# FFN up-projection pass: forming the gate-times-up product on the vector engine with a fused multiply-and-reduce

A Trainium2 kernel in raw Bass, reviewed for correctness before it was run.

## The reference

~~~python
import numpy as np
import jax
import jax.numpy as jnp
def _softmax(x, axis=-1):
    return jax.nn.softmax(x, axis=axis)
def _gelu(x):
    return jax.nn.gelu(x, approximate=True)
def _silu(x):
    return jax.nn.silu(x)
def _sigmoid(x):
    return jax.nn.sigmoid(x)
def _layernorm(x, axis=-1, eps=1e-05):
    m = jnp.mean(x, axis=axis, keepdims=True)
    v = jnp.var(x, axis=axis, keepdims=True)
    return (x - m) / jnp.sqrt(v + eps)
def _scatter_add(tgt, idx, src, axis=0):
    return tgt.at[idx].add(src)
def _segment_sum(src, seg, n):
    return jax.ops.segment_sum(src, seg, n)
kernel_name = 'mk_decoder_postln_d1_seqx_r2_952c42'
def setup_inputs(seed: int=0):
    np.random.seed(seed)
    _w = jnp.asarray
    def _rec_inputs():
        import jax
        import jax.numpy as jnp
        _rk = jax.random.key(seed)
        x = -0.000125 + 0.9999 * jax.random.normal(jax.random.fold_in(_rk, 1), (16, 512, 512), jnp.float32)
        _lenS = 512 - jax.random.randint(jax.random.fold_in(_rk, 7), (16,), 0, max(1, 512 // 4) + 1, jnp.int32)
        _lenS2 = 512 - jax.random.randint(jax.random.fold_in(_rk, 8), (16,), 0, max(1, 512 // 4) + 1, jnp.int32)
        _ctx_1024P = jax.random.normal(jax.random.fold_in(_rk, 11), (16, 16, 512), jnp.float32)
        _ctx_1024c = jax.random.dirichlet(jax.random.fold_in(_rk, 511), 0.3 * jnp.ones((16,), jnp.float32), (16, 512))
        _ctx_1024t = jnp.einsum('bsk,bkd->bsd', _ctx_1024c, _ctx_1024P)
        _ctx_1024t = _ctx_1024t * jax.lax.rsqrt(jnp.mean(jnp.square(_ctx_1024t)) + 1e-12) * 0.953939
        ctx_1024 = -1.52775e-05 + 0.999936 * (_ctx_1024t + 0.3 * jax.random.normal(jax.random.fold_in(_rk, 611), (16, 512, 512), jnp.float32))
        return (x, ctx_1024)
    x, ctx_1024 = _rec_inputs()
    def _L0_attn_setup():
        import jax, jax.numpy as jnp
        import numpy as np
        _SCAN_CHUNK = 32
        def _causal_decay_scan(x, decay, init):
            B, H, T, D = x.shape
            C = min(_SCAN_CHUNK, T)
            assert T % C == 0
            nC = T // C
            log_decay = jnp.log(jnp.clip(decay.astype(jnp.float32), 1e-08, None))
            c_idx = jnp.arange(C, dtype=jnp.float32)
            log_p = log_decay[..., None] * c_idx.reshape(1, 1, C, 1)
            p = jnp.exp(log_p)
            inv_p = jnp.exp(-log_p)
            init_p = jnp.exp(log_decay[..., None] * (c_idx + 1.0).reshape(1, 1, C, 1))
            xc = x.reshape(B, H, nC, C, D).transpose(2, 0, 1, 3, 4).astype(jnp.float32)
            def step(state, chunk):
                cs = jnp.cumsum(chunk * inv_p, axis=2)
                out = cs * p + state[:, :, None, :] * init_p
                return (out[:, :, -1, :], out)
            _, outs = jax.lax.scan(step, init.astype(jnp.float32), xc)
            return outs.transpose(1, 2, 0, 3, 4).reshape(B, H, T, D).astype(x.dtype)
        def _phi(x):
            return jax.nn.elu(x) + 1.0
        key = jax.random.key(seed)
        ks = jax.random.split(key, 5)
        B, T, hidden, H = (4, 2048, 512, 16)
        s = 1.0 / np.sqrt(hidden)
        x = jax.random.normal(ks[0], (B, T, hidden), dtype=jnp.float32)
        Wqkv = jax.random.normal(ks[1], (3 * hidden, hidden), dtype=jnp.float32) * s
        Wout = jax.random.normal(ks[2], (hidden, hidden), dtype=jnp.float32) * s
        Wgate = jax.random.normal(ks[3], (hidden, hidden), dtype=jnp.float32) * s
        bgate = jnp.zeros((hidden,), dtype=jnp.float32)
        logit = float(np.log(0.95 / 0.05))
        decay_param = jnp.full((H,), logit, dtype=jnp.float32)
        return {'x': x, 'Wqkv': Wqkv, 'Wout': Wout, 'Wgate': Wgate, 'bgate': bgate, 'decay_param': decay_param}
    _L0_attn_all = _L0_attn_setup()
    _L0_attn_in = {k: v for k, v in _L0_attn_all.items() if k in ('Wqkv', 'Wout', 'Wgate', 'bgate', 'decay_param')}
    del _L0_attn_all
    def _L0_xattn_setup():
        import jax, jax.numpy as jnp
        import numpy as np
        DECAY = 0.9
        key = jax.random.key(seed)
        k1, k2, k3 = jax.random.split(key, 3)
        B, S, D = (8, 2048, 512)
        q = jax.random.normal(k1, (B, S, D), dtype=jnp.float32)
        k = jax.random.normal(k2, (B, S, D), dtype=jnp.float32)
        v = jax.random.normal(k3, (B, S, D), dtype=jnp.float32)
        return {'q': q, 'k': k, 'v': v}
    _L0_xattn_all = _L0_xattn_setup()
    _L0_xattn_in = {k: v for k, v in _L0_xattn_all.items() if k in ()}
    del _L0_xattn_all
    def _L0_ffn_setup():
        import jax, jax.numpy as jnp
        import numpy as np
        BLOCK = 32
        W_BITS = 4
        ACT_BITS = 16
        def act_qdq(x):
            qmax = 2.0 ** (ACT_BITS - 1) - 1.0
            scale = jnp.maximum(jnp.max(jnp.abs(x)) / qmax, 1e-12)
            return jnp.clip(jnp.round(x / scale), -qmax - 1.0, qmax) * scale
        def fixed_qdq_u16(x):
            scale = 1.0 / 65536.0
            return jnp.clip(jnp.round(x / scale), 0.0, 65535.0) * scale
        def lpbq_dequant(w):
            O, I = w.shape
            qmax = 2.0 ** (W_BITS - 1) - 1.0
            wb = w.reshape(O, I // BLOCK, BLOCK)
            s = jnp.maximum(jnp.max(jnp.abs(wb), axis=-1, keepdims=True) / qmax, 1e-12)
            wq = jnp.clip(jnp.round(wb / s), -qmax - 1.0, qmax) * s
            return wq.reshape(O, I)
        key = jax.random.key(seed)
        k1, k2, k3, k4 = jax.random.split(key, 4)
        B, S, H, I = (2, 2048, 512, 1536)
        x = jax.random.normal(k1, (B, S, H), jnp.float32)
        w_gate = jax.random.normal(k2, (I, H), jnp.float32) * 0.02
        w_up = jax.random.normal(k3, (I, H), jnp.float32) * 0.02
        w_down = jax.random.normal(k4, (H, I), jnp.float32) * 0.02
        return {'x': x, 'w_gate': w_gate, 'w_up': w_up, 'w_down': w_down}
    _L0_ffn_all = _L0_ffn_setup()
    _L0_ffn_in = {k: v for k, v in _L0_ffn_all.items() if k in ('w_gate', 'w_up', 'w_down')}
    del _L0_ffn_all
    return {'x': x, 'ctx_1024': ctx_1024, 'L0_attn_Wqkv': _L0_attn_in['Wqkv'], 'L0_attn_Wout': _L0_attn_in['Wout'], 'L0_attn_Wgate': _L0_attn_in['Wgate'], 'L0_attn_bgate': _L0_attn_in['bgate'], 'L0_attn_decay_param': _L0_attn_in['decay_param'], 'L0_ffn_w_gate': _L0_ffn_in['w_gate'], 'L0_ffn_w_up': _L0_ffn_in['w_up'], 'L0_ffn_w_down': _L0_ffn_in['w_down']}
def reference(x, ctx_1024, L0_attn_Wqkv, L0_attn_Wout, L0_attn_Wgate, L0_attn_bgate, L0_attn_decay_param, L0_ffn_w_gate, L0_ffn_w_up, L0_ffn_w_down):
    import jax
    import jax.numpy as jnp
    def _L0_attn_ref(x, Wqkv, Wout, Wgate, bgate, decay_param):
        import jax, jax.numpy as jnp
        import numpy as np
        _SCAN_CHUNK = 32
        def _causal_decay_scan(x, decay, init):
            B, H, T, D = x.shape
            C = min(_SCAN_CHUNK, T)
            assert T % C == 0
            nC = T // C
            log_decay = jnp.log(jnp.clip(decay.astype(jnp.float32), 1e-08, None))
            c_idx = jnp.arange(C, dtype=jnp.float32)
            log_p = log_decay[..., None] * c_idx.reshape(1, 1, C, 1)
            p = jnp.exp(log_p)
            inv_p = jnp.exp(-log_p)
            init_p = jnp.exp(log_decay[..., None] * (c_idx + 1.0).reshape(1, 1, C, 1))
            xc = x.reshape(B, H, nC, C, D).transpose(2, 0, 1, 3, 4).astype(jnp.float32)
            def step(state, chunk):
                cs = jnp.cumsum(chunk * inv_p, axis=2)
                out = cs * p + state[:, :, None, :] * init_p
                return (out[:, :, -1, :], out)
            _, outs = jax.lax.scan(step, init.astype(jnp.float32), xc)
            return outs.transpose(1, 2, 0, 3, 4).reshape(B, H, T, D).astype(x.dtype)
        def _phi(x):
            return jax.nn.elu(x) + 1.0
        B, T, hidden = x.shape
        H = decay_param.shape[0]
        D = hidden // H
        qkv = x @ Wqkv.T
        q, k, v = jnp.split(qkv, 3, axis=-1)
        q = q.reshape(B, T, H, D).transpose(0, 2, 1, 3)
        k = k.reshape(B, T, H, D).transpose(0, 2, 1, 3)
        v = v.reshape(B, T, H, D).transpose(0, 2, 1, 3)
        q = _phi(q)
        k = _phi(k)
        decay = jax.nn.sigmoid(decay_param).reshape(1, H, 1)
        kv_init = jnp.zeros((B, H, D), dtype=x.dtype)
        ksum_init = jnp.zeros((B, H, D), dtype=x.dtype)
        running_kv = _causal_decay_scan(k * v, decay, kv_init)
        running_ksum = _causal_decay_scan(k, decay, ksum_init)
        den = jnp.clip(jnp.sum(q * running_ksum, axis=-1, keepdims=True), 1e-06, None)
        out = q * running_kv / den
        v_direct = v.transpose(0, 2, 1, 3).reshape(B, T, hidden)
        out = out.transpose(0, 2, 1, 3).reshape(B, T, hidden)
        g = jax.nn.sigmoid(out @ Wgate.T + bgate)
        out = g * out + (1.0 - g) * v_direct
        return out @ Wout.T
    def _L0_xattn_ref(q, k, v):
        import jax, jax.numpy as jnp
        import numpy as np
        DECAY = 0.9
        kv = jnp.swapaxes(k * v, 0, 1)
        def step(r, kv_t):
            r = DECAY * r + kv_t
            return (r, r)
        r0 = jnp.zeros(q.shape[:1] + q.shape[2:], dtype=q.dtype)
        _, rs = jax.lax.scan(step, r0, kv)
        return q * jnp.swapaxes(rs, 0, 1)
    def _L0_ffn_ref(x, w_gate, w_up, w_down):
        import jax, jax.numpy as jnp
        import numpy as np
        BLOCK = 32
        W_BITS = 4
        ACT_BITS = 16
        def act_qdq(x):
            qmax = 2.0 ** (ACT_BITS - 1) - 1.0
            scale = jnp.maximum(jnp.max(jnp.abs(x)) / qmax, 1e-12)
            return jnp.clip(jnp.round(x / scale), -qmax - 1.0, qmax) * scale
        def fixed_qdq_u16(x):
            scale = 1.0 / 65536.0
            return jnp.clip(jnp.round(x / scale), 0.0, 65535.0) * scale
        def lpbq_dequant(w):
            O, I = w.shape
            qmax = 2.0 ** (W_BITS - 1) - 1.0
            wb = w.reshape(O, I // BLOCK, BLOCK)
            s = jnp.maximum(jnp.max(jnp.abs(wb), axis=-1, keepdims=True) / qmax, 1e-12)
            wq = jnp.clip(jnp.round(wb / s), -qmax - 1.0, qmax) * s
            return wq.reshape(O, I)
        x = act_qdq(x)
        up = act_qdq(x @ lpbq_dequant(w_up).T)
        gate = act_qdq(x @ lpbq_dequant(w_gate).T)
        sig = fixed_qdq_u16(jax.nn.sigmoid(gate))
        gate = act_qdq(gate * sig)
        o = act_qdq(gate * up)
        return o @ lpbq_dequant(w_down).T
    x = _layernorm(x + _L0_attn_ref(x, L0_attn_Wqkv, L0_attn_Wout, L0_attn_Wgate, L0_attn_bgate, L0_attn_decay_param), axis=-1)
    x = _layernorm(x + _L0_xattn_ref(x, ctx_1024, ctx_1024), axis=-1)
    x = _layernorm(x + _L0_ffn_ref(x, L0_ffn_w_gate, L0_ffn_w_up, L0_ffn_w_down), axis=-1)
    return x
_drawn_inputs = setup_inputs
def setup_inputs(seed=0):
    import zlib
    import numpy as np
    out = dict(_drawn_inputs(seed))
    spreads = {'L0_attn_bgate': (0.0, 0.356), 'L0_attn_decay_param': (2.944438934326172, 0.6)}
    factors = {'L0_attn_Wgate': 23.084}
    for name, (base, spread) in spreads.items():
        noise = np.random.default_rng([zlib.crc32(name.encode()), seed]).standard_normal(out[name].shape)
        drawn = base * np.exp(spread * noise) if base else spread * noise
        out[name] = jnp.asarray(drawn.astype(out[name].dtype))
    for name, factor in factors.items():
        out[name] = (out[name] * factor).astype(out[name].dtype)
    return out
~~~

## The kernel before

This version passed the check below.

Parts that the change does not touch are left out, as marked.

~~~python
import math
import numpy as np
import concourse.bass as bass
from concourse import mybir
from contextlib import ExitStack
F32 = mybir.dt.float32
F32R = mybir.dt.float32r
I16 = mybir.dt.int16
U16 = mybir.dt.uint16
ALU = mybir.AluOpType
ACT = mybir.ActivationFunctionType
AX = mybir.AxisListType
P = 128
NB, T, HID = 16, 512, 512
NH = 16
INNER = 1536
KC = HID // P
TT = T // P
MT = INNER // P
QB = 32
NQB = T // QB
WG = 4
NWG = 3 * MT // WG
XDECAY = 0.9
LN_EPS = 1e-5
QMAX16 = 32767.0
QMAX4 = 7.0
TINY = 1e-12
MAGIC = 1.5 * 2.0 ** 23
SIG_STEP = 2.0 ** -16
SIG_MAGIC = MAGIC * SIG_STEP
# ... lines 32 to 47 left out
def phase_semaphore(nc, used, name):
    handle = nc.alloc_semaphore(name)
    used.append(handle)
    return handle
def prepare_weights(nc, w_attn, w_ffn, w_ffn_t, wah, wal):
    NA = 5
    AR = 3
    with ExitStack() as ctx:
        used = []
        ctx.callback(lambda: (nc.clear_and_free_semaphores(used), nc.all_engine_barrier()))
        def sb(name, shape, dt=F32):
            return ctx.enter_context(nc.sbuf_tensor(name, shape, dt))
        def sem(name):
            return phase_semaphore(nc, used, name)
# ... lines 62 to 70 left out
        turned = [ctx.enter_context(nc.psum_tensor(f"w_turned{i}", [P, WG, T], F32)) for i in range(2)]
# ... lines 72 to 84 left out
        with nc.Block() as block:
# ... lines 86 to 127 left out
            def _(dve):
# ... lines 129 to 132 left out
                def scales(g, u, k):
# ... lines 134 to 136 left out
                    dve.tensor_reduce(blk_max[:, u], blocks(w_raw[:, u]), AX.X,
                                      ALU.max, apply_absolute_value=True).then_inc(max_ready, 1)
                    dve.wait_ge(max_ready, g + 1)
                    dve.tensor_scalar(blk_scale[:, u], blk_max[:, u], 1.0 / QMAX4, TINY,
                                      ALU.mult, ALU.max).then_inc(scale_ready, 1)
                    dve.wait_ge(scale_ready, g + 1)
                    dve.reciprocal(blk_inv[:, u], blk_scale[:, u]).then_inc(inv_ready, 1)
# ... lines 144 to 203 left out
def attention_phase(nc, xT, x, ctx_in, b_gate, decay_in, wah, wal, x2_dram, amax_x2):
    with ExitStack() as ctx:
        used = []
        ctx.callback(lambda: (nc.clear_and_free_semaphores(used), nc.all_engine_barrier()))
        def sb(name, shape, dt=F32):
            return ctx.enter_context(nc.sbuf_tensor(name, shape, dt))
        def sem(name):
            return phase_semaphore(nc, used, name)
# ... lines 212 to 251 left out
        qk_ps = [ctx.enter_context(nc.psum_tensor(f"qk_ps{i}", [P, 2, T], F32)) for i in range(2)]
        v_ps = [ctx.enter_context(nc.psum_tensor(f"v_ps{i}", [P, T], F32)) for i in range(2)]
        mix_ps = [ctx.enter_context(nc.psum_tensor(f"mix_ps{i}", [P, T], F32)) for i in range(2)]
# ... lines 255 to 283 left out
        NPOOL = 16
        with nc.Block() as block:
# ... lines 286 to 318 left out
            def _(pool):
# ... lines 320 to 327 left out
                D = HID // NH
# ... lines 329 to 432 left out
            def _(dve):
# ... lines 434 to 437 left out
                dve.wait_ge(const_dve, 2)
                dve.tensor_scalar(decay[:], decay[:], 1e-8, None, ALU.max).then_inc(const_dve, 1)
                dve.wait_ge(const_pool, NPOOL)
                dve.tensor_tensor_scan(stripf, c09[:, 0:1].to_broadcast([P, T]), stripf, 0.0,
# ... lines 442 to 453 left out
                def front_scans(b, c, par, between=None):
                    n = KC * b + c
                    sl = c % 2
                    dve.wait_ge(e_ready, n + 1)
                    dve.scalar_tensor_tensor(phi[:, sl], qk_ps[sl][:], 0.0, phi[:, sl], ALU.max, ALU.add).then_inc(phi_ready, 1)
                    dve.wait_ge(phi_ready, n + 1)
                    wait(dve, den_ready, b)
# ... lines 461 to 497 left out
                def reciprocals(b):
                    dve.wait_ge(den_ready, b + 1)
                    dve.tensor_scalar(den_rec[:], den_bank, 1e-6, None, ALU.max).then_inc(den_clipped, 1)
                    dve.wait_ge(den_clipped, b + 1)
                    dve.reciprocal(den_rec[:], den_rec[:]).then_inc(rec_ready, 1)
# ... lines 503 to 526 left out
                def largest(s):
                    dve.wait_ge(norm_ready[1], TT * s)
                    dve.tensor_reduce(amax_step[:], xrow[:].rearrange("p j c -> p (j c)"), AX.X, ALU.max,
                                      apply_absolute_value=True).then_inc(amax_step_ready, 1)
                    dve.wait_ge(amax_step_ready, s)
                    dve.tensor_tensor(amax_x2[:], amax_x2[:], amax_step[:], ALU.max).then_inc(amax_taken, 1)
                    dve.wait_ge(amax_taken, s)
                def step(s, par, front, back, nxt, due=True):
# ... lines 535 to 717 left out
NCH = NB * 3
CH = 4 * T
QUICK = 2
GM = 4
NG = MT // GM
NS = 2 * NB
def quantizer(dve, scale, inv, amax, sem, count):
    dve.tensor_scalar(scale, amax, 1.0 / QMAX16, TINY, ALU.mult, ALU.max).then_inc(sem, 1)
    dve.wait_ge(sem, count + 1)
    dve.reciprocal(inv, scale).then_inc(sem, 1)
    dve.wait_ge(sem, count + 2)
    return count + 2
def ffn_phase(nc, x2_dram, w_ffn_t, q_dram, up_dram, gate_dram, gs_dram, amax_x2, out):
    SILU_SURE = 0.28
    with ExitStack() as ctx:
        used = []
        ctx.callback(lambda: (nc.clear_and_free_semaphores(used), nc.all_engine_barrier()))
        def sb(name, shape, dt=F32):
            return ctx.enter_context(nc.sbuf_tensor(name, shape, dt))
        def sem(name):
            return phase_semaphore(nc, used, name)
# ... lines 739 to 741 left out
        raw = sb("ff_raw", [P, 3, CH])
        group = sb("ff_group", [P, 3, CH])
        q16 = sb("ff_q16", [P, 2, KC, T], I16)
        hi = sb("ff_hi", [P, 2, KC, T], F32R)
        lo = sb("ff_lo", [P, 2, KC, T], F32R)
        g16 = sb("ff_g16", [P, 2, CH], I16)
        sr16 = sb("ff_sr16", [P, 2, CH], U16)
        gs16 = sb("ff_gs16", [P, 3, CH], I16)
        prod = sb("ff_prod", [P, 2, CH])
        cand_g = sb("ff_cand_g", [P, QUICK, T], I16)
        cand_u = sb("ff_cand_u", [P, QUICK, T], I16)
        ident = sb("ff_ident", [P, P])
        gate_max = sb("ff_gate_max", [P, 2, NCH])
        up_max = sb("ff_up_max", [P, NCH])
        cell_max = sb("ff_cell_max", [P, NCH * GM])
        gate_top = sb("ff_gate_top", [P, 2])
# ... lines 758 to 779 left out
        x2 = raw
        up16, o16, x2_res = g16, sr16, group
        banks = [ctx.enter_context(nc.psum_tensor(f"ff_ps{i}", [P, T], F32)) for i in range(8)]
        turn_ps, out_ps = banks[0:2], banks[2:8]
# ... lines 784 to 798 left out
        g16_ready, sig_ready, sr_ready, gs_ready = sem("ff_g16_ready"), sem("ff_sig_ready"), sem("ff_sr_ready"), sem("ff_gs_ready")
        up_max_ready, prod_ready, cell_ready = sem("ff_up_max_ready"), sem("ff_prod_ready"), sem("ff_cell_ready")
        sc, packed_ready, all_ready, decided = sem("ff_sc"), sem("ff_packed_ready"), sem("ff_all_ready"), sem("ff_decided")
        cand_in, cand_ready, cand_prod, o_max_part, o_reduced = (
# ... lines 803 to 825 left out
        with nc.Block() as block:
            @block.sync
            def _(sp):
# ... lines 829 to 842 left out
                def gate_step(b, par, ahead, loads=True):
                    for g in range(NG):
                        sp.wait_ge(evacuated, GM * (NG * b + g + 1))
                        sp.dma_start(gate_dram[NG * b + g], group[:, g]).then_inc(stored[g], 16)
                        if g == 1 and ahead:
                            store_q(b + 1, 1 - par)
# ... lines 849 to 852 left out
                def up_step(b, par, ahead):
                    if ahead:
                        load_q(b + 1, 1 - par, 16 * (NB // 2))
                    for g in range(NG):
# ... lines 857 to 860 left out
                        sp.wait_ge(gs_ready, t + 1)
                        sp.dma_start(gs_dram[b, g], gs16[:, g]).then_inc(gs_stored[g], 16)
                        sp.wait_ge(evacuated, GM * (NG * (NB + b) + g + 1))
                        sp.dma_start(up_dram[t], group[:, g]).then_inc(stored[g], 16)
                load_x2(0, 0)
                load_weights(0)
# ... lines 867 to 901 left out
                def load_gs(b, g):
                    sp.dma_start(gs16[:, g], gs_dram[b, g]).then_inc(d_gs_in[g], 16)
                every = all_needed(sp)
                with sp.If(every > 0):
                    sp.dma_start(group[:, 0], gate_dram[0]).then_inc(a_in, 16)
                    with sp.Fori(0, NCH - 1) as t:
                        sp.wait_ge(a_gs, t + 1)
                        sp.dma_start(group[:, 0], gate_dram[t + 1]).then_inc(a_in, 16)
                    sp.wait_ge(gs_again, 1)
                    sp.dma_start(group[:, 0], gate_dram[0]).then_inc(b_in, 16)
                    sp.dma_start(group[:, 1], up_dram[0]).then_inc(b_in, 16)
                    with sp.Fori(0, NCH - 1) as t:
                        sp.wait_ge(b_gs, t + 1)
                        sp.dma_start(gs_chunks[t], gs16[:, 0]).then_inc(b_stored, 16)
                        sp.wait_ge(b_taken, t + 2)
                        sp.dma_start(group[:, 0], gate_dram[t + 1]).then_inc(b_in, 16)
                        sp.dma_start(group[:, 1], up_dram[t + 1]).then_inc(b_in, 16)
                    sp.wait_ge(b_gs, NCH)
                    sp.dma_start(gs_chunks[NCH - 1], gs16[:, 0]).then_inc(b_stored, 16)
                    sp.wait_ge(b_stored, 16 * NCH)
                    sp.wait_ge(b_taken, NCH + 1)
                    for g in range(NG):
                        load_gs(0, g)
                with sp.Else():
                    cells = [sp.value_load(best_at[0:1, n:n + 1], min_val=0, max_val=NCH * GM - 1) for n in range(QUICK)]
                    for n in range(QUICK):
                        chunk = nc.s_assert_within(cells[n] >> 2, 0, NCH - 1, skip_runtime_bounds_check_because=(
                            "a cell below NCH * GM shifted by two is below NCH"))
                        cols = bass.ds((cells[n] & 3) * T, T)
                        sp.dma_start(cand_g[:, n], gs_chunks[chunk, :, cols]).then_inc(cand_in, 16)
                        sp.dma_start(prod[:, 0, n * T:(n + 1) * T], up_dram[chunk, :, cols]).then_inc(cand_in, 16)
                    sp.wait_ge(cell_ready, NCH)
                    for g in range(NG):
# ... lines 935 to 957 left out
            def _(pool):
                pool.memset(ident[:], 0.0).then_inc(consts, 1)
                pool.memset(mhalf[:], -0.5).then_inc(consts, 1)
                pool.partition_all_reduce(amax_x2[:], amax_x2[:], P, bass.bass_isa.ReduceOp.max).then_inc(amax_all, 1)
                pool.wait_ge(consts, 2)
                pool.affine_select(out=ident[:], in_=ident[:], compare_op=ALU.not_equal, fill=1.0,
                                   base=0, pattern=[[-1, P]], channel_multiplier=1).then_inc(consts, 1)
                pool.wait_ge(gate_top_ready, 2)
                pool.partition_all_reduce(gate_top_all[:], gate_top[:], P, bass.bass_isa.ReduceOp.max).then_inc(gate_top_known, 1)
                def round_sigmoid(b, par, g, first=False):
                    t = NG * b + g
# ... lines 969 to 986 left out
                pool.wait_ge(packed_ready, 2)
                pool.partition_all_reduce(packed_all[:], packed[:], P, bass.bass_isa.ReduceOp.max).then_inc(all_ready, 1)
                every = all_needed(pool)
                with pool.If(every > 0):
                    pool.wait_ge(gs_max_part, 1)
                    pool.partition_all_reduce(amax_gs[:], amax_gs[:], P, bass.bass_isa.ReduceOp.max).then_inc(gs_reduced, 1)
                with pool.Else():
                    pool.memset(part_max[:], 0.0).then_inc(gs_reduced, 1)
# ... lines 995 to 1005 left out
                pool.wait_ge(o_max_part, 1)
                pool.partition_all_reduce(amax_o[:], amax_o[:], P, bass.bass_isa.ReduceOp.max).then_inc(o_reduced, 1)
                round_up(0, 0, 0, True)
                round_up(0, 0, 1, True)
# ... lines 1010 to 1021 left out
            def _(act):
# ... lines 1023 to 1039 left out
                def evacuate(s, par, g, tiles):
                    for m in tiles:
                        n = MT * s + GM * g + m
                        act.wait_ge(out_ready, n + 1)
                        act.activation(group[:, g, m * T:(m + 1) * T], out_ps[(GM * g + m) % 6][:], ACT.Copy,
                                       scale=s_x).then_inc(evacuated, 1)
                def gate_step(b, par, ahead, first=False):
# ... lines 1047 to 1053 left out
                        if g == 1 and ahead:
                            quantize(b + 1, 1 - par)
                def gate_chunk_16(b, par, g, first=False):
                    t = NG * b + g
                    act.wait_ge(raw_in[g], 16 * (b + 1))
                    if not (first and g < 2):
                        act.wait_ge(gs_ready, t - 1)
                    act.activation(g16[:, (NG * par + g) % 2], raw[:, g], ACT.Copy, scale=inv_g).then_inc(g16_ready, 1)
                def gate_chunk_sigmoid(b, par, g):
                    t = NG * b + g
                    act.wait_ge(g16_ready, t + 1)
                    act.activation(raw[:, g], g16[:, (NG * par + g) % 2], ACT.Sigmoid, scale=s_g).then_inc(sig_ready, 1)
                def up_step(b, par, ahead, first=False):
                    for g in range(NG):
                        nb, npar, ng = (b, par, g + 1) if g < NG - 1 else (b + 1, 1 - par, 0)
                        more = g < NG - 1 or ahead
                        act.wait_ge(stored[g], 16 * (NB + b))
                        if first:
                            act.wait_ge(gate_max_ready, 2 * (NG * (NB - 1) + g) + 2)
                        else:
                            act.wait_ge(up_max_ready, NG * (b - 1) + g + 1)
                            act.wait_ge(prod_ready, NG * (b - 1) + g + 1)
                        evacuate(NB + b, par, g, (0, 1))
                        if more:
                            gate_chunk_16(nb, npar, ng, first and ng > 0)
                        evacuate(NB + b, par, g, (2,))
                        if more:
                            gate_chunk_sigmoid(nb, npar, ng)
                        evacuate(NB + b, par, g, (3,))
                        if first and g < NG - 1:
                            weights_high(NG + g + 1)
                        if not ahead:
                            weights_high(2 * NG + g)
                        if g == 1 and ahead:
                            high(b + 1, 1 - par)
                weights_high(0)
                act.wait_ge(scale_ready, 2)
                quantize(0, 0)
                gate_step(0, 0, True, True)
                gate_step(1, 1, True)
                with act.Fori(1, (NB - 2) // 2) as i:
                    for u in range(2):
                        gate_step(2 * i + u, u, True)
                gate_step(NB - 2, 0, True)
                act.wait_ge(stored[0], 16 * (NB - 1))
                act.wait_ge(gate_max_ready, 2 * (NG * (NB - 2)) + 2)
                evacuate(NB - 1, 1, 0, range(GM))
                weights_high(NG)
                act.wait_ge(stored[1], 16 * (NB - 1))
                act.wait_ge(gate_max_ready, 2 * (NG * (NB - 2) + 1) + 2)
                evacuate(NB - 1, 1, 1, range(GM))
                high(0, 0)
                act.wait_ge(stored[2], 16 * (NB - 1))
                act.wait_ge(gate_max_ready, 2 * (NG * (NB - 2) + 2) + 2)
                evacuate(NB - 1, 1, 2, range(GM))
                act.wait_ge(top_ready, 1)
                act.activation(top_sig[:], top16[:, 0:1], ACT.Sigmoid, scale=s_g).then_inc(top_sig_ready, 1)
                gate_chunk_16(0, 0, 0, True)
                gate_chunk_sigmoid(0, 0, 0)
                up_step(0, 0, True, True)
                with act.Fori(0, (NB - 2) // 2) as i:
                    for u in range(2):
                        up_step(2 * i + 1 + u, (1 + u) % 2, True)
                up_step(NB - 1, 1, False)
                every = all_needed(act)
                with act.If(every > 0):
                    def gate_again(inc16, incsig, ready16, k, src):
                        act.activation(g16[:, 0], src, ACT.Copy, scale=inv_g).then_inc(inc16, 1)
                        act.wait_ge(ready16, k)
                        act.activation(src, g16[:, 0], ACT.Sigmoid, scale=s_g).then_inc(incsig, 1)
                    with act.Fori(0, NCH) as t:
                        act.wait_ge(a_in, 16 * t + 16)
                        gate_again(a_g16, a_sig, a_g16, t + 1, group[:, 0])
                    act.wait_ge(gs_again, 1)
                    with act.Fori(0, NCH) as t:
                        act.wait_ge(b_in, 32 * t + 32)
                        act.activation(g16[:, 1], group[:, 1], ACT.Copy, scale=inv_u).then_inc(b_u16, 1)
                        gate_again(b_g16, b_sig, b_g16, t + 1, group[:, 0])
                with act.Else():
                    act.wait_ge(cand_in, 32 * QUICK)
                    act.activation(cand_u[:].rearrange("p n t -> p (n t)"), prod[:, 0, 0:QUICK * T], ACT.Copy,
                                   scale=inv_u).then_inc(cand_ready, 1)
                def normalise(b, par):
                    act.wait_ge(nmr_ready, b + 1)
                    for j in range(TT):
                        cols = slice(j * HID, (j + 1) * HID)
                        act.activation(x2_res[:, par, cols], x2_res[:, par, cols], ACT.Identity, scale=rstd[:, j:j + 1],
                                       bias=nmr[:, j:j + 1]).then_inc(norm_ready, 1)
                    act.wait_ge(norm_ready, TT * (b + 1))
                    act.dma_start(out[b], x2_res[:, par]).then_inc(d_stored[par], 16)
                def oh_chunk(b, par, g):
                    t = NG * b + g
                    act.wait_ge(o16_ready, t + 1)
                    if not (isinstance(b, int) and b == 0 and g < 2):
                        act.wait_ge(part_used, TT * (t - 1))
                    sl = (NG * par + g) % 2
                    act.activation(flat(hi[:, sl]), o16[:, sl].bitcast(I16), ACT.Copy).then_inc(oh_ready, 1)
                def down_step(b, par, back):
                    oh_chunk(b, par, 0)
                    if back:
                        normalise(b - 2, par)
                    oh_chunk(b, par, 1)
                    oh_chunk(b, par, 2)
                down_step(0, 0, False)
                down_step(1, 1, False)
                with act.Fori(1, NB // 2) as i:
                    for u in range(2):
                        down_step(2 * i + u, u, True)
                normalise(NB - 2, 0)
                normalise(NB - 1, 1)
            @block.vector
            def _(dve):
                def weights_low(i):
                    dve.wait_ge(wh_ready, i + 1)
                    dve.tensor_tensor(group_of(wl, i), w_stage[:, i % 2], group_of(wh, i).bitcast(F32),
                                      ALU.subtract).then_inc(wl_ready, 1)
                def low(s, par):
                    for c in range(KC):
                        dve.wait_ge(hi_ready, KC * s + c + 1)
                        dve.tensor_tensor(lo[:, par, c], q16[:, par, c], hi[:, par, c].bitcast(F32),
                                          ALU.subtract).then_inc(lo_ready, 1)
                def gate_step(b, par, ahead, first=False):
                    for g in range(NG):
                        t = NG * b + g
                        if g == 2 and ahead:
                            low(b + 1, 1 - par)
                        if first and g > 0:
                            weights_low(g)
                        dve.wait_ge(evacuated, GM * (t + 1))
                        dve.tensor_reduce(gate_max[:, 0, bass.ds(t, 1)], group[:, g], AX.X, ALU.max).then_inc(gate_max_ready, 1)
                        dve.tensor_reduce(gate_max[:, 1, bass.ds(t, 1)], group[:, g], AX.X, ALU.min, negate=True).then_inc(gate_max_ready, 1)
                def gated(b, par, g):
                    t = NG * b + g
                    sl = (NG * par + g) % 2
                    dve.wait_ge(sr_ready, t + 1)
                    if not (isinstance(b, int) and b == 0):
                        dve.wait_ge(gs_stored[g], 16 * b)
                    dve.scalar_tensor_tensor(gs16[:, g], sr16[:, sl], gs_factor, g16[:, sl], ALU.mult, ALU.mult).then_inc(gs_ready, 1)
                def up_step(b, par, ahead, first=False):
                    for g in range(NG):
                        t = NG * b + g
                        nb, npar, ng = (b, par, g + 1) if g < NG - 1 else (b + 1, 1 - par, 0)
                        if g == 2 and ahead:
                            low(NB + b + 1, 1 - par)
                        if first and g > 0:
                            weights_low(NG + g)
                        dve.wait_ge(evacuated, GM * (NG * (NB + b) + g + 1))
                        dve.tensor_reduce(up_max[:, bass.ds(t, 1)], group[:, g], AX.X, ALU.max,
                                          apply_absolute_value=True).then_inc(up_max_ready, 1)
                        dve.wait_ge(gs_ready, t + 1)
                        dve.tensor_tensor(prod[:, 0], gs16[:, g], group[:, g], ALU.mult).then_inc(prod_ready, 1)
                        dve.wait_ge(prod_ready, t + 1)
                        dve.tensor_reduce(cell_max[:, bass.ds(GM * t, GM)], prod[:, 0].rearrange("p (m t) -> p m t", t=T), AX.X,
                                          ALU.max, apply_absolute_value=True).then_inc(cell_ready, 1)
                        if g < NG - 1 or ahead:
                            gated(nb, npar, ng)
                        if not ahead and g < NG - 1:
                            weights_low(2 * NG + g)
                dve.wait_ge(amax_all, 1)
                dve.tensor_scalar(s_x, amax_x2[:], 1.0 / QMAX16, TINY, ALU.mult, ALU.max).then_inc(scale_ready, 1)
                dve.wait_ge(scale_ready, 1)
                dve.reciprocal(inv_x, s_x).then_inc(scale_ready, 1)
                dve.wait_ge(scale_ready, 2)
                weights_low(0)
                low(0, 0)
                gate_step(0, 0, True, True)
                with dve.Fori(0, (NB - 2) // 2) as i:
                    for u in range(2):
                        gate_step(2 * i + 1 + u, (1 + u) % 2, True)
                gate_step(NB - 1, 1, False)
                dve.wait_ge(gate_max_ready, 2 * NCH)
                for n in range(2):
                    dve.tensor_reduce(gate_top[:, n:n + 1], gate_max[:, n], AX.X, ALU.max).then_inc(gate_top_ready, 1)
                weights_low(NG)
                low(NB, 0)
                dve.wait_ge(gate_top_known, 1)
                dve.tensor_tensor(gmag[:], gate_top_all[:, 0:1], gate_top_all[:, 1:2], ALU.max).then_inc(sc, 1)
                dve.wait_ge(sc, 1)
                n = quantizer(dve, s_g, inv_g, gmag[:], sc, 1)
                dve.tensor_scalar(top16[:, 0:1], gate_top_all[:, 0:1], inv_g, 0.0, ALU.mult, ALU.add).then_inc(top_ready, 1)
                dve.tensor_scalar(tmp[:, 3:4], s_g, SIG_STEP, None, ALU.mult).then_inc(sc, 1)
                dve.wait_ge(top_sig_ready, 1)
                dve.tensor_scalar(top_sr[:, 0:1], top_sig[:], 65536.0, 0.0, ALU.mult, ALU.add).then_inc(top_ready, 1)
                dve.wait_ge(top_ready, 2)
                dve.tensor_tensor(amax_gs[:], top16[:, 0:1], top_sr[:, 0:1], ALU.mult).then_inc(top_ready, 1)
                dve.wait_ge(top_ready, 3)
                dve.wait_ge(sc, 4)
                dve.tensor_tensor(tmp[:, 4:5], amax_gs[:], tmp[:, 3:4], ALU.mult).then_inc(sc, 1)
                dve.wait_ge(sc, 5)
                n = quantizer(dve, s_gs, inv_gs, tmp[:, 4:5], sc, 5)
                dve.tensor_tensor(gs_factor, tmp[:, 3:4], inv_gs, ALU.mult).then_inc(gs_known, 1)
                dve.wait_ge(gs_known, 1)
                gated(0, 0, 0)
                up_step(0, 0, True, True)
                with dve.Fori(0, (NB - 2) // 2) as i:
                    for u in range(2):
                        up_step(2 * i + 1 + u, (1 + u) % 2, True)
                up_step(NB - 1, 1, False)
                dve.wait_ge(up_max_ready, NCH)
                dve.tensor_reduce(packed[:, 0:1], up_max[:], AX.X, ALU.max).then_inc(packed_ready, 1)
                dve.wait_ge(cell_ready, NCH)
                dve.tensor_copy(packed[:, 1:], cell_max[:]).then_inc(packed_ready, 1)
                dve.memset(amax_o[:], 0.0).then_inc(sc, 1)
                dve.wait_ge(all_ready, 1)
                dve.max(best[:], packed_all[:, 1:]).then_inc(sc, 1)
                dve.wait_ge(sc, 9)
                n = quantizer(dve, s_u, inv_u, packed_all[:, 0:1], sc, 9)
                dve.max_index(best_at[:], best[:], packed_all[:, 1:]).then_inc(sc, 1)
                dve.scalar_tensor_tensor(tmp[:, 1:2], s_u, 2.0 * QMAX16, best[:, QUICK:QUICK + 1], ALU.mult, ALU.add).then_inc(sc, 1)
                dve.wait_ge(sc, 13)
                dve.tensor_tensor(tmp[:, 2:3], tmp[:, 1:2], best[:, 0:1], ALU.is_ge).then_inc(sc, 1)
                dve.wait_ge(sc, 14)
                dve.scalar_tensor_tensor(tmp[:, 5:6], tmp[:, 4:5], SILU_SURE, tmp[:, 2:3], ALU.is_lt, ALU.max).then_inc(sc, 1)
                dve.wait_ge(sc, 15)
                dve.tensor_copy(go_through[:], tmp[:, 5:6]).then_inc(decided, 1)
                every = all_needed(dve)
                with dve.If(every > 0):
                    dve.memset(amax_gs[:], 0.0).then_inc(a_taken, 1)
                    with dve.Fori(0, NCH) as t:
                        dve.wait_ge(a_sig, t + 1)
                        dve.tensor_scalar(sr16[:, 0], group[:, 0], 65536.0, 0.0, ALU.mult, ALU.add).then_inc(a_sr, 1)
                        dve.wait_ge(a_sr, t + 1)
                        dve.tensor_tensor(prod[:, 0], g16[:, 0], sr16[:, 0], ALU.mult).then_inc(a_gs, 1)
                        dve.wait_ge(a_gs, t + 1)
                        dve.wait_ge(a_taken, t + 1)
                        dve.tensor_reduce(part_max[:], prod[:, 0], AX.X, ALU.max, apply_absolute_value=True).then_inc(a_max, 1)
                        dve.wait_ge(a_max, t + 1)
                        dve.tensor_tensor(amax_gs[:], amax_gs[:], part_max[:], ALU.max).then_inc(a_taken, 1)
                    dve.wait_ge(a_taken, NCH + 1)
                    dve.tensor_copy(part_max[:], amax_gs[:]).then_inc(gs_max_part, 1)
                    dve.wait_ge(gs_reduced, 1)
                    dve.tensor_tensor(tmp[:, 4:5], tmp[:, 3:4], amax_gs[:], ALU.mult).then_inc(sc, 1)
                    dve.wait_ge(sc, 16)
                    quantizer(dve, s_gs, inv_gs, tmp[:, 4:5], sc, 16)
                    dve.tensor_tensor(gs_factor, tmp[:, 3:4], inv_gs, ALU.mult).then_inc(gs_again, 1)
                    dve.wait_ge(gs_again, 1)
                    dve.memset(amax_o[:], 0.0).then_inc(b_taken, 1)
                    dve.wait_ge(b_taken, 1)
                    def product_again(t):
                        dve.wait_ge(b_sig, t + 1)
                        dve.tensor_scalar(sr16[:, 0], group[:, 0], 65536.0, 0.0, ALU.mult, ALU.add).then_inc(b_sr, 1)
                        dve.wait_ge(b_sr, t + 1)
                        wait(dve, b_stored, 16 * t)
                        dve.scalar_tensor_tensor(gs16[:, 0], sr16[:, 0], gs_factor, g16[:, 0], ALU.mult, ALU.mult).then_inc(b_gs, 1)
                        dve.wait_ge(b_gs, t + 1)
                        dve.wait_ge(b_u16, t + 1)
                        dve.tensor_tensor(prod[:, 0], gs16[:, 0], g16[:, 1], ALU.mult).then_inc(b_prod, 1)
                        dve.wait_ge(b_prod, t + 1)
                        dve.tensor_reduce(part_max[:], prod[:, 0], AX.X, ALU.max, apply_absolute_value=True).then_inc(b_max, 1)
                        dve.wait_ge(b_max, t + 1)
                        dve.tensor_tensor(amax_o[:], amax_o[:], part_max[:], ALU.max).then_inc(b_taken, 1)
                        dve.wait_ge(b_taken, t + 2)
                    product_again(0)
                    with dve.Fori(1, NCH) as t:
                        product_again(t)
                    dve.memset(part_max[:], 0.0).then_inc(o_max_part, 1)
                with dve.Else():
                    dve.wait_ge(cand_ready, 1)
                    dve.tensor_tensor(prod[:, 1, 0:QUICK * T], cand_g[:].rearrange("p n t -> p (n t)"),
                                      cand_u[:].rearrange("p n t -> p (n t)"), ALU.mult).then_inc(cand_prod, 1)
                    dve.wait_ge(cand_prod, 1)
                    dve.tensor_reduce(amax_o[:], prod[:, 1, 0:QUICK * T], AX.X, ALU.max, apply_absolute_value=True).then_inc(o_max_part, 1)
                weights_low(2 * NG + NG - 1)
                dve.wait_ge(o_reduced, 1)
                dve.tensor_tensor(tmp[:, 0:1], s_gs, s_u, ALU.mult).then_inc(o_known, 1)
                dve.wait_ge(o_known, 1)
                dve.tensor_tensor(tmp[:, 1:2], tmp[:, 0:1], amax_o[:], ALU.mult).then_inc(o_known, 1)
                dve.wait_ge(o_known, 2)
                quantizer(dve, s_o, inv_o, tmp[:, 1:2], o_known, 2)
                dve.tensor_tensor(o_factor, tmp[:, 0:1], inv_o, ALU.mult).then_inc(o_known, 1)
                dve.wait_ge(o_known, 5)
                def product(b, par, g):
                    t = NG * b + g
                    sl = (NG * par + g) % 2
                    dve.wait_ge(d_gs_in[g], 16 * (b + 1))
                    dve.wait_ge(up16_ready, t + 1)
                    wait(dve, ol_ready, t - 1)
                    dve.scalar_tensor_tensor(o16[:, sl].bitcast(I16), gs16[:, g], o_factor, up16[:, sl],
                                             ALU.mult, ALU.mult).then_inc(o16_ready, 1)
                def ol_chunk(b, par, g):
                    sl = (NG * par + g) % 2
                    dve.wait_ge(oh_ready, NG * b + g + 1)
                    dve.tensor_tensor(flat(lo[:, sl]), o16[:, sl].bitcast(I16), flat(hi[:, sl]).bitcast(F32),
                                      ALU.subtract).then_inc(ol_ready, 1)
                def sums(b, par, k):
                    dve.wait_ge(d_x2_in[par], 16 * (k + 1))
                    for j in range(TT):
                        n = TT * b + j + 1
                        cols = slice(j * HID, (j + 1) * HID)
                        dve.wait_ge(part_used, TT * (NG * b + NG - 1) + j + 1)
                        dve.scalar_tensor_tensor(x2_res[:, par, cols], banks[TT * par + j][:], s_o, x2_res[:, par, cols],
                                                 ALU.mult, ALU.add).then_inc(sum_ready, 1)
                        dve.wait_ge(sum_ready, n)
                        dve.bn_stats(stats[:, j], x2_res[:, par, cols]).then_inc(stats_ready, 1)
                    wait(dve, norm_ready, TT * b)
                    dve.wait_ge(stats_ready, TT * (b + 1))
                    row_moments(dve, stats, msum[:], mdiff[:], msq[:], var_eps[:], moments_ready, square_ready, ve_ready, b + 1)
                def norm_bias(b):
                    dve.wait_ge(rstd_ready, b + 1)
                    dve.scalar_tensor_tensor(nmr[:], msum[:], -0.5, rstd[:], ALU.mult, ALU.mult).then_inc(nmr_ready, 1)
                def down_step(b, par, k=None, bias=True, ahead=True):
# ... lines 1355 to 1443 left out
def decoder(nc, xT, x, ctx_in, w_attn, w_ffn, b_gate, decay, out):
    def scratch(name, shape, dt=F32):
        return nc.dram_tensor(name, shape, dt, kind="Internal").ap()
# ... lines 1447 to 1452 left out
    with ExitStack() as ctx:
        amax_x2 = ctx.enter_context(nc.sbuf_tensor("amax_x2", [P, 1], F32))
        with ExitStack() as attn:
            wah = attn.enter_context(nc.sbuf_tensor("wah", [P, KC, 5, T], F32R))
            wal = attn.enter_context(nc.sbuf_tensor("wal", [P, KC, 5, T], F32R))
# ... lines 1458 to 1460 left out
def kernel(**inputs):
# ... lines 1462 to 1478 left out
    args = [nc.dram_tensor(f"in_{k}", v.shape, mybir.dt.from_np(v.dtype), kind="ExternalInput").ap()
            for k, v in arrays.items()]
    out = nc.dram_tensor("out_rows", (NB, P, TT, HID), F32, kind="ExternalOutput").ap()
# ... lines 1482 to 1486 left out
~~~

## The change

In the vector engine's up_step, the product of the quantised gated activations and the up projection is formed chunk by chunk, so that the largest cells can be found later. The change replaces the plain multiply with one instruction that still writes the full product to `prod[:, 0]` and also reduces it by maximum along the row. The per-chunk result goes to the chunk's column of `up_max`. Semaphores and their counts stay as they were.

~~~diff
--- before.py
+++ after.py
@@ -1200,9 +1200,9 @@
                         dve.wait_ge(evacuated, GM * (NG * (NB + b) + g + 1))
                         dve.tensor_reduce(up_max[:, bass.ds(t, 1)], group[:, g], AX.X, ALU.max,
                                           apply_absolute_value=True).then_inc(up_max_ready, 1)
                         dve.wait_ge(gs_ready, t + 1)
-                        dve.tensor_tensor(prod[:, 0], gs16[:, g], group[:, g], ALU.mult).then_inc(prod_ready, 1)
+                        dve.tensor_tensor_reduce(prod[:, 0], gs16[:, g], group[:, g], 1.0, -3e38, ALU.mult, ALU.max, up_max[:, bass.ds(t, 1)]).then_inc(prod_ready, 1)
                         dve.wait_ge(prod_ready, t + 1)
                         dve.tensor_reduce(cell_max[:, bass.ds(GM * t, GM)], prod[:, 0].rearrange("p (m t) -> p m t", t=T), AX.X,
                                           ALU.max, apply_absolute_value=True).then_inc(cell_ready, 1)
                         if g < NG - 1 or ahead:
~~~

## The check

The check is the build for the chip, then a run in the instruction-level simulator with its race detector on. The run must end, and the outputs must be finite and agree with the reference within bounds. The ways it can end:

A. it passes
B. a data race: two accesses to the same memory (SBUF, PSUM or DRAM) that nothing orders, a PSUM bank conflict among them
C. a semaphore race: a wait that different increments can meet, or an increment or clear that is not ordered with a wait and can change what the wait sees
D. deadlock or hang: instructions wait on each other for ever, whether the build finds the cycle, the simulator stops, or the run times out
E. NaN or inf turns up in an output or on the way
F. wrong values: finite, but they differ from the reference by more than the check allows
G. a read of memory that was never written or still holds another tile's data, or an access out of bounds
H. the build refuses the kernel: no space, an operand or instruction that the hardware rules do not allow, or a check of the builder such as low-precision accumulation
I. the chip stops the program with an error

## The review, before the run

**What changed.** The multiply becomes `dve.tensor_tensor_reduce(prod[:, 0], gs16[:, g], group[:, g], 1.0, -3e38, ALU.mult, ALU.max, up_max[:, bass.ds(t, 1)])`. It keeps the full output and `.then_inc(prod_ready, 1)`. It gains a second destination, column t of `up_max`.

**Write after write on `up_max[:, t]` (least trusted place).** Just above, `dve.tensor_reduce(up_max[:, bass.ds(t, 1)], group[:, g], ...)` writes the same column and raises `up_max_ready`. Between the two writers stands only `dve.wait_ge(gs_ready, t + 1)`.

- `gs_ready` reaches t + 1 in `gated(...)`. That call runs at the end of the previous trip, or before `up_step(0, ...)` for t = 0.
- That increment therefore precedes this trip's `tensor_reduce`. For t = 0, `gs_ready` is 1 before the `up_max` reduction is issued; for t = 1 it is 2 after trip 0. The wait says nothing about the column's first write.
- No `dve.wait_ge(up_max_ready, t + 1)` stands there. DVE's only wait on `up_max_ready` is the one at NCH = 48, after all trips.
- ACT's waits on `up_max_ready` protect `group` and are not passed back to DVE before the second write.

Program order is weak cover. The Trainium skill's VectorE page says the drain after an operation is no data-visibility fence. The file follows that: the visible same-engine conflicts are closed by a semaphore, for example `wait_ge(scale_ready, 1)` before `reciprocal`, or `a_max` and `a_taken` around `part_max`. The old reuse of `prod[:, 0]` is covered too, because `gs_ready` for the next trip rises after the cell reduction. The new pair has no such cover. It occurs on all 48 trips, so a detector that does not accept queue order for two writes reports it at t = 0.

**Values, if program order is accepted.** The column then holds max(gs16 * up) instead of max|up|.

- The packed maximum feeds `quantizer(dve, s_u, inv_u, packed_all[:, 0:1], sc, 9)`. gs16 reaches about 32767, so with up peaking near 2, s_u goes from about 6e-5 to order 1.
- `up16` then rounds to 0 or ±1 for most elements, where up has a spread near 0.45.
- The test `s_u * 2 * QMAX16 + best[2] >= best[0]` becomes about twice the maximum product against the maximum, so the go-through branch is taken.
- Most of the FFN term is lost: roughly 0.09 rms beside a residual of order 1. That is finite but too far off to expect agreement. So even without a race report the version does not pass.

**Checked and safe.**
- The later read of `up_max` into `packed` is ordered: each trip waits `prod_ready >= t + 1` on DVE, and the accumulator's instruction carries that increment.
- `prod_ready` is still raised once per trip. ACT's waits `NG * (b - 1) + g + 1` and DVE's `t + 1` still match.
- `up_max_ready` still totals 48, and `cell_ready` is unchanged. No new deadlock.
- `group[:, g]` is not refilled until ACT sees both `up_max_ready` and `prod_ready`. The stored DMA is waited for as before.
- `gs16[:, g]` is rewritten only after `prod_ready`.
- Shapes: `prod[:, 0]`, `gs16[:, g]` and `group[:, g]` are all [128, 2048]; the accumulator is [128, 1]. The int16 with fp32 mix was already used.
- All operands start at partition 0, so no quadrant problem arises.
- The seed -3e38 is finite in fp32 and is replaced by any real product. No NaN source appears.

**Remaining doubt.** The builder could refuse the fused instruction or its register-addressed accumulator. The `tensor_reduce` above already uses that dynamic column as an output, so this is a lesser risk.

Chances: A 2%, B 58%, C 1%, D 1%, E 1%, F 27%, G 1%, H 8%, I 1%.

Forecast: B

## The result

The version failed with a data race.

~~~text
RaceCondition: Single-core race (core 0)
WRITE(ff_up_max) without proper synchronization with prior op WRITE(ff_up_max) which is DVE instruction #1619, but this WRITE is only synchronized with DVE instructions through #1618.
Prior Instruction I-5818 : DVE TensorReduce wait:S[ff_evacuated]>=196 out=[dt.float32@ff_up_max_set:[[48, 128], [1, 1]]] in=[dt.float32@ff_group_set:[[6144, 128], [1, 2048]]] op=AluOpType.max axis=AxisListType.X apply_absolute_value=True  update:S[ff_up_max_ready]++1
Current Instruction I-5820 : DVE TENSOR_TENSOR_REDUCE_MULT_MAX wait:S[ff_gs_ready]>=1 out=[dt.float32@ff_prod_set:[[4096, 128], [1, 2048]], dt.float32@ff_up_max_set:[[48, 128], [1, 1]]] in=[dt.int16@ff_gs16_set:[[6144, 128], [1, 2048]], dt.float32@ff_group_set:[[6144, 128], [1, 2048]], -300000000000000000000000000000000000000, 1] isa_opcode=174 verify=True op_name=TENSOR_TENSOR_REDUCE_MULT_MAX rd1_en=True subdim=0 shape=CustomDveShape.TTSS imm2=0.0 row=1 perf_max=0 stateful=False 
Prior Instruction Traceback:
  File 
~~~

## The repair

A later version passed the same check. Against the failing version:

~~~diff
--- before.py
+++ after.py
@@ -1195,19 +1195,19 @@
                         nb, npar, ng = (b, par, g + 1) if g < NG - 1 else (b + 1, 1 - par, 0)
                         if g == 2 and ahead:
                             low(NB + b + 1, 1 - par)
                         if first and g > 0:
                             weights_low(NG + g)
                         dve.wait_ge(evacuated, GM * (NG * (NB + b) + g + 1))
                         dve.tensor_reduce(up_max[:, bass.ds(t, 1)], group[:, g], AX.X, ALU.max,
                                           apply_absolute_value=True).then_inc(up_max_ready, 1)
                         dve.wait_ge(gs_ready, t + 1)
-                        dve.tensor_tensor_reduce(prod[:, 0], gs16[:, g], group[:, g], 1.0, -3e38, ALU.mult, ALU.max, up_max[:, bass.ds(t, 1)]).then_inc(prod_ready, 1)
+                        dve.tensor_tensor_reduce(prod[:, 0], gs16[:, g], group[:, g], 1.0, -3e38, ALU.mult, ALU.max, part_max[:]).then_inc(prod_ready, 1)
                         dve.wait_ge(prod_ready, t + 1)
                         dve.tensor_reduce(cell_max[:, bass.ds(GM * t, GM)], prod[:, 0].rearrange("p (m t) -> p m t", t=T), AX.X,
                                           ALU.max, apply_absolute_value=True).then_inc(cell_ready, 1)
                         if g < NG - 1 or ahead:
                             gated(nb, npar, ng)
                         if not ahead and g < NG - 1:
                             weights_low(2 * NG + g)
                 dve.wait_ge(amax_all, 1)
                 dve.tensor_scalar(s_x, amax_x2[:], 1.0 / QMAX16, TINY, ALU.mult, ALU.max).then_inc(scale_ready, 1)
~~~

## Why

**Where it happens.** In the vector engine's `up_step`, two instructions of one trip write the same column of `up_max`:

- `dve.tensor_reduce(up_max[:, bass.ds(t, 1)], group[:, g], AX.X, ALU.max, ...)`, which raises `up_max_ready`.
- `dve.tensor_tensor_reduce(prod[:, 0], gs16[:, g], group[:, g], 1.0, -3e38, ALU.mult, ALU.max, up_max[:, bass.ds(t, 1)])`, the changed line, whose last operand is a second output.

Before the change the second instruction wrote only `prod[:, 0]`, so it had no conflict with the first.

**Which trip.** The prior instruction waits for `S[ff_evacuated]>=196`. The code waits for `GM * (NG * (NB + b) + g + 1)`. With GM = 4, NG = 12 / 4 = 3, NB = 16 and b = g = 0 this is 4 × 49 = 196. The current instruction waits for `S[ff_gs_ready]>=1`, which is `t + 1` with t = 0. The report is therefore about the first trip, `up_step(0, 0, True, True)`.

**Why nothing orders them.** The only wait between the two is `dve.wait_ge(gs_ready, t + 1)`. For t = 0 that count comes from `gated(0, 0, 0)`, called just before `up_step`, so its increment precedes the reduction. The wait proves that the gating multiply has finished and says nothing of the reduction. The message agrees: the prior write is DVE instruction #1619 and the later write "is only synchronized with DVE instructions through #1618". The gating multiply is the DVE compute instruction directly before the reduction in the code, so #1618 fits it, though the message does not name it. The reduction's own semaphore, `up_max_ready`, is waited for on DVE, in the lines shown, only at `dve.wait_ge(up_max_ready, NCH)`, after all trips. The pattern recurs on every trip.

**The repair.** One operand changes: the fused reduction now goes to `part_max[:]`. `up_max` again has one writer per column.

The new target is ordered. Each trip waits `dve.wait_ge(prod_ready, t + 1)` after the fused instruction, so the next trip's write to `part_max` follows it. Pool's `pool.memset(part_max[:], 0.0)` comes after `pool.wait_ge(packed_ready, 2)`, and DVE's later uses come after all trips. In the lines shown, nothing reads `part_max` before something writes it anew, so the fused maximum is a discarded result.

**Cure or silence.** This is a cure, because it also restores the meaning of `up_max`. That tensor feeds `packed[:, 0:1]` and then the scale `s_u`, which needs max|up|. With the failing line the column would end as the signed maximum of gs16 × up if the second write landed last. Adding `dve.wait_ge(up_max_ready, t + 1)` before the fused line should remove the race report but keep that wrong scale (not run).

**Not settled.** The run stopped at the race, so how far the values would have been off was not measured. The declaration of `part_max` is left out above; its use elsewhere as the output of a row reduction fits one column.

## On a chip

Yes, on the code's evidence: if the two writes land in program order, `up_max` holds the maximum of the products instead of max|up|, so `s_u` is far too large and the up projection is quantised too coarsely; this was not run. The unordered pair is a lesser hazard: the Trainium skill's VectorE page says the drain is not a data-visibility fence and measures stale same-engine reads, but nothing shown measures two writes of this kind.

## The review in hindsight

The review was right in letter and place. The deciding step was to ask what the one wait between the two writers proves: "The wait says nothing about the column's first write." It then checked that DVE waits for `up_max_ready` only at NCH, and that the file closes other same-engine conflicts with semaphores, so program order could not be counted on. It also named t = 0 as the first trip to be reported, which the counts 196 and 1 in the message confirm.

Its second finding, that the column would hold the wrong quantity even in program order, matters for the repair: it shows why the output had to move and why a wait alone would not do. The size of the error it estimated was not tested by any run. No real flaw appears in the steps that led to the forecast.

## What to carry to other kernels

When a plain operation is replaced by a fused one, treat the added accumulator as a new write: list that buffer's other writers and readers, and find the wait that orders each pair, also on the same engine. A wait between two instructions helps only if its count cannot be reached before the first of them finishes. Then ask whether the buffer still holds what its later reader expects, since a wait can order two writes and still leave the wrong value.
